# Moving more of the weight staging, and the beta-bias products, beside the routing groups

A Trainium2 kernel in raw Bass, reviewed for correctness before it was run.

## The reference

~~~python
import numpy as np
import jax
import jax.numpy as jnp
def _softmax(x, axis=-1):
    return jax.nn.softmax(x, axis=axis)
def _gelu(x):
    return jax.nn.gelu(x, approximate=True)
def _silu(x):
    return jax.nn.silu(x)
def _sigmoid(x):
    return jax.nn.sigmoid(x)
def _layernorm(x, axis=-1, eps=1e-05):
    m = jnp.mean(x, axis=axis, keepdims=True)
    v = jnp.var(x, axis=axis, keepdims=True)
    return (x - m) / jnp.sqrt(v + eps)
def _scatter_add(tgt, idx, src, axis=0):
    return tgt.at[idx].add(src)
def _segment_sum(src, seg, n):
    return jax.ops.segment_sum(src, seg, n)
kernel_name = 'mk_gnn_ffn_d1_gnn_r8_df852d'
def setup_inputs(seed: int=0):
    np.random.seed(seed)
    _w = jnp.asarray
    def _rec_inputs():
        import jax
        import jax.numpy as jnp
        _gk = jax.random.key(seed)
        x = -0.0001884 + 1 * jax.random.normal(jax.random.fold_in(_gk, 1), (12500, 256), jnp.float32)
        _s = jax.random.randint(jax.random.fold_in(_gk, 2), (100000,), 0, 12500, jnp.int32)
        _d = jax.random.randint(jax.random.fold_in(_gk, 3), (100000,), 0, 12500, jnp.int32)
        _loop = jnp.arange(12500, dtype=jnp.int32)
        src = jnp.concatenate([_s, _d, _loop])
        dst = jnp.concatenate([_d, _s, _loop])
        _o = jnp.argsort(dst, stable=True)
        src = src[_o]
        dst = dst[_o]
        edge_weight = -0.000423496 + 0.100023 * jax.random.normal(jax.random.fold_in(_gk, 12), (212500,), jnp.float32)
        return (x, src, dst, edge_weight)
    x, src, dst, edge_weight = _rec_inputs()
    def _L0_gnn_setup():
        import jax, jax.numpy as jnp
        import numpy as np
        BLOCK_DIMS = [8] * 32
        def _mask_indices():
            d = sum(BLOCK_DIMS)
            mask = np.ones((d, d), dtype=np.int8)
            off = 0
            for b in BLOCK_DIMS:
                mask[off:off + b, off:off + b] = 0
                off += b
            rows, cols = np.nonzero(mask)
            return (d, rows.astype(np.int32), cols.astype(np.int32))
        key = jax.random.key(seed)
        k1, k2 = jax.random.split(key)
        d, rows, cols = _mask_indices()
        N = 62500
        X = jax.random.normal(k1, (N, d), dtype=jnp.float32)
        w_est = 0.1 * jax.random.normal(k2, (rows.shape[0],), dtype=jnp.float32)
        return {'X': X, 'w_est': w_est, 'rows': jnp.asarray(rows), 'cols': jnp.asarray(cols)}
    _L0_gnn_all = _L0_gnn_setup()
    _L0_gnn_in = {k: v for k, v in _L0_gnn_all.items() if k in ()}
    del _L0_gnn_all
    def _L0_ffn_setup():
        import jax, jax.numpy as jnp
        import numpy as np
        E = 8
        K = 2
        D = 256
        H = 512
        DOUT = 256
        EPS = 1e-05
        key = jax.random.key(seed)
        ks = jax.random.split(key, 9)
        s = 0.02
        return {'x': jax.random.normal(ks[0], (4, 1024, D), jnp.float32), 'gamma': 1.0 + 0.05 * jax.random.normal(ks[1], (D,), jnp.float32), 'beta': 0.05 * jax.random.normal(ks[2], (D,), jnp.float32), 'Wr': 0.01 * jax.random.normal(ks[3], (D, E), jnp.float32), 'br': jnp.zeros((E,), jnp.float32), 'W1': s * jax.random.normal(ks[4], (E, D, H), jnp.float32), 'b1': s * jax.random.normal(ks[5], (E, H), jnp.float32), 'W2': s * jax.random.normal(ks[6], (E, H, DOUT), jnp.float32), 'b2': s * jax.random.normal(ks[7], (E, DOUT), jnp.float32)}
    _L0_ffn_all = _L0_ffn_setup()
    _L0_ffn_in = {k: v for k, v in _L0_ffn_all.items() if k in ('gamma', 'beta', 'Wr', 'br', 'W1', 'b1', 'W2', 'b2')}
    del _L0_ffn_all
    return {'x': x, 'src': src, 'dst': dst, 'edge_weight': edge_weight, 'L0_ffn_gamma': _L0_ffn_in['gamma'], 'L0_ffn_beta': _L0_ffn_in['beta'], 'L0_ffn_Wr': _L0_ffn_in['Wr'], 'L0_ffn_br': _L0_ffn_in['br'], 'L0_ffn_W1': _L0_ffn_in['W1'], 'L0_ffn_b1': _L0_ffn_in['b1'], 'L0_ffn_W2': _L0_ffn_in['W2'], 'L0_ffn_b2': _L0_ffn_in['b2']}
def reference(x, src, dst, edge_weight, L0_ffn_gamma, L0_ffn_beta, L0_ffn_Wr, L0_ffn_br, L0_ffn_W1, L0_ffn_b1, L0_ffn_W2, L0_ffn_b2):
    import jax
    import jax.numpy as jnp
    def _L0_gnn_ref(X, w_est, rows, cols):
        import jax, jax.numpy as jnp
        import numpy as np
        BLOCK_DIMS = [8] * 32
        def _mask_indices():
            d = sum(BLOCK_DIMS)
            mask = np.ones((d, d), dtype=np.int8)
            off = 0
            for b in BLOCK_DIMS:
                mask[off:off + b, off:off + b] = 0
                off += b
            rows, cols = np.nonzero(mask)
            return (d, rows.astype(np.int32), cols.astype(np.int32))
        d = X.shape[1]
        W = jnp.zeros((d, d), dtype=X.dtype).at[rows, cols].set(w_est)
        return X @ W
    def _L0_ffn_ref(x, gamma, beta, Wr, br, W1, b1, W2, b2):
        import jax, jax.numpy as jnp
        import numpy as np
        E = 8
        K = 2
        D = 256
        H = 512
        DOUT = 256
        EPS = 1e-05
        mu = jnp.mean(x, axis=-1, keepdims=True)
        var = jnp.mean(jnp.square(x - mu), axis=-1, keepdims=True)
        xn = (x - mu) * jax.lax.rsqrt(var + EPS) * gamma + beta
        logits = jnp.einsum('bsd,de->bse', xn, Wr) + br
        top_vals, top_idx = jax.lax.top_k(logits, K)
        w = jax.nn.softmax(top_vals, axis=-1)
        w_full = jnp.einsum('bsk,bske->bse', w, jax.nn.one_hot(top_idx, E, dtype=w.dtype))
        y = jnp.zeros(x.shape[:-1] + (DOUT,), x.dtype)
        for e in range(E):
            h = jax.nn.gelu(jnp.einsum('bsd,dh->bsh', xn, W1[e]) + b1[e], approximate=False)
            y_e = jnp.einsum('bsh,hd->bsd', h, W2[e]) + b2[e]
            y = y + y_e * w_full[..., e, None]
        return y
    x = x + _L0_gnn_ref(_layernorm(x, axis=-1), edge_weight, src, dst)
    x = x + _L0_ffn_ref(_layernorm(x, axis=-1)[None], L0_ffn_gamma, L0_ffn_beta, L0_ffn_Wr, L0_ffn_br, L0_ffn_W1, L0_ffn_b1, L0_ffn_W2, L0_ffn_b2)[0]
    return x
_drawn_inputs = setup_inputs
def setup_inputs(seed=0):
    import zlib
    import numpy as np
    out = dict(_drawn_inputs(seed))
    spreads = {'L0_ffn_br': (0.0, 0.1)}
    factors = {'L0_ffn_gamma': 5.996, 'L0_ffn_beta': 5.055, 'L0_ffn_b1': 8.0, 'L0_ffn_b2': 4.26}
    for name, (base, spread) in spreads.items():
        noise = np.random.default_rng([zlib.crc32(name.encode()), seed]).standard_normal(out[name].shape)
        drawn = base * np.exp(spread * noise) if base else spread * noise
        out[name] = jnp.asarray(drawn.astype(out[name].dtype))
    for name, factor in factors.items():
        out[name] = (out[name] * factor).astype(out[name].dtype)
    return out
~~~

## The kernel before

This version passed the check below.

Parts that the change does not touch are left out, as marked.

~~~python
import numpy as np
import concourse.bass as bass
from concourse import mybir
from contextlib import ExitStack
F32 = mybir.dt.float32
F32R = mybir.dt.float32r
BF16 = mybir.dt.bfloat16
I32 = mybir.dt.int32
U32 = mybir.dt.uint32
ALU = mybir.AluOpType
ACT = mybir.ActivationFunctionType
AX = mybir.AxisListType
P = 128
N, D = 12500, 256
NEDGE = 212500
E, H = 8, 512
EPS = 1e-5
KD, KH = D // P, H // P
EROWS, ECOLS = 125, NEDGE // 125
EBLK = -(-ECOLS // P)
ELAST = ECOLS - (EBLK - 1) * P
EPARTS = ((0, 112), (112, EROWS))
EHALF = ((0, 7 * P), (7 * P, ECOLS))
ROW0 = 9
PICK = 8
ROUNDS = -(-EBLK * EROWS // PICK)
G = 7
TILES = -(-N // P)
GROUPS = TILES // G
PARTS = ((0, 4), (4, G))
PAIRS = [(s, min(s + 2, G)) for s in range(0, G, 2)]
NP = len(PAIRS)
LAST = N - (TILES - 1) * P
PAIR = 2 * P
NPAIR = (2 * N - E) // PAIR + E
CAP = (TILES + 2) * P
SPARE = 2
TABLE = NPAIR + 7
SLOTS = E * CAP + SPARE * P
META = 4
ROW = D + META
OUT_ROWS = N + PAIR
PIECES = E * KD
WHOLE = 2 * PIECES
BESIDE = 12
FIRST_BESIDE = 2
WBUFS = 5
MIDDLE = PIECES + WBUFS
WBUF = [n % 2 if n < BESIDE else (n - BESIDE) % WBUFS for n in range(WHOLE)]
ZB = 2
MB = 4
YB = 4
UN = 4
RZ = 3
TAIL = UN + NPAIR % UN
def wait_from(engine, sem, value):
    if not isinstance(value, int) or value > 0:
        engine.wait_ge(sem, value)
def used(g, q):
    return NP * g + max(q - 1, 0)
def turn_of(n):
    return sum(WBUF[m] == WBUF[n] for m in range(n))
def last_user(n):
    return max((m for m in range(n) if WBUF[m] == WBUF[n]), default=-1)
def wait_apart(engine, sem, value, apart):
    engine.wait_ge(sem, value)
    engine.sem_inc(apart, 1)
X_STEPS = 26
STATS_STEPS = 26
ROUTE_STEPS = 16
PLACE_STEPS = 10
def experts(nc, engine, tile_expert, i):
    _, numbers = nc.values_load_multi_w_load_instructions(
        tile_expert[0:1, bass.ds(UN * i, 8)], engines=(engine.engine,), min_val=0, max_val=E - 1,
        skip_runtime_bounds_check_because="the table is cut off at the last expert")
    return numbers
class Steps:
    def __init__(self, engine, sem, start):
# ... lines 79 to 82 left out
    def wait(self, apart=None):
        self.engine.wait_ge(self.sem, self.start + self.n)
        if apart is not None:
            self.engine.sem_inc(apart, 1)
    def then(self, ins):
        self.did(ins)
        self.wait()
def build(nc, x, src, dst, edge_weight, gamma, beta, Wr, br, W1, b1, W2, b2, out):
    ctx = ExitStack()
    with ctx:
        def sb(name, shape, dt):
            return ctx.enter_context(nc.sbuf_tensor(name, shape, dt))
        def sem(name):
            return ctx.enter_context(nc.semaphore(name))
        slots = nc.dram_tensor("slots", [SLOTS, ROW], F32, kind="Internal").ap()
        w1 = sb("w1", [P, E, 2, KD, H], F32R)
        w1h, w1l = w1[:, :, 0, :, :], w1[:, :, 1, :, :]
        w2h = sb("w2h", [P, E, KH, D], F32R)
        w2l = sb("w2l", [P, E, KH, D], F32R)
        ident = sb("ident", [P, P], F32)
        ones = sb("ones", [P, P], F32)
# ... lines 104 to 178 left out
        def front(name, shape, dt):
            return front_ctx.enter_context(nc.sbuf_tensor(name, shape, dt))
# ... lines 181 to 183 left out
        XG = G * D
# ... lines 185 to 196 left out
        ECT = EBLK * EROWS
# ... lines 198 to 223 left out
        psum = ctx.enter_context(nc.psum_tensor("psum", [P, 8, 512], F32))
# ... lines 225 to 310 left out
        def _(sp):
            load_edges(sp, src, 0)
            sp.dma_start(wr[:, :, :], Wr.rearrange("(k p) e -> p k e", p=P)).then_inc(small_in, 16)
            with nc.allow_non_contiguous_dma(reason="two values a partition"):
                sp.dma_start(gam[:, :], gamma.rearrange("(k p) -> p k", p=P)).then_inc(small_in, 16)
                sp.dma_start(bet[:, :], beta.rearrange("(k p) -> p k", p=P)).then_inc(small_in, 16)
            sp.dma_start(brb[:, :], br.rearrange("(a e) -> a e", a=1).to_broadcast([P, E])).then_inc(small_in, 16)
            sp.wait_ge(block_turned, EBLK)
            def load_x(g, b, h, full=True):
                lo, hi = PARTS[h]
                if full or h == 0:
                    sp.dma_start(xg[b][:, lo:hi, :], x_tiled[:, bass.ds(g * G + lo, hi - lo), :]).then_inc(x_in[b][h], 16)
                else:
                    sp.dma_start(xg[b][:, lo:hi - 1, :], x_tiled[:, g * G + lo:g * G + hi - 1, :]).then_inc(x_in[b][h], 16)
                    sp.dma_start(xg[b][0:LAST, G - 1, :], x[(TILES - 1) * P:N, :]).then_inc(x_in[b][h], 16)
            def turn_over(g, b, load=True, full=True):
                for h, (lo, hi) in enumerate(PARTS):
                    sp.wait_ge(g_added, NP * g + (hi + 1) // 2)
# ... lines 329 to 332 left out
            w2_pieces = W2.rearrange("(i u) (k p) d -> i u k p d", u=2, p=P)
            def load_w(n):
                m = last_user(n)
                if m >= 0:
                    sp.wait_ge(w_low, m + 1)
                    if m >= PIECES:
                        sp.wait_ge(w_read, m - PIECES + 1)
                i, u, k = (n % PIECES) // 4, (n // 2) % 2, n % 2
                if n < PIECES:
                    sp.dma_start(wst[WBUF[n]].rearrange("p (k d) -> p k d", k=2),
                                 w2_pieces[i:i + 1, u, 2 * k:2 * k + 2, :, :].rearrange("a k p d -> p (a k) d")).then_inc(stage_in[WBUF[n]], 16)
                else:
                    sp.dma_start(wst[WBUF[n]], w1_pieces[i:i + 1, u, k, :, :].rearrange("a p h -> p (a h)")).then_inc(stage_in[WBUF[n]], 16)
            for h in range(2):
                load_x(0, 0, h)
            sp.wait_ge(table_ready, 1)
            for h in range(2):
                load_x(1, 1, h)
            for u in range(2):
                turn_over(u, u)
            with nc.allow_non_contiguous_dma(reason="a column for each expert and block"):
                sp.dma_start(b1raw[:, :], b1.rearrange("e (k p) -> p (e k)", p=P)).then_inc(b1_in, 16)
            for n in range(2):
                load_w(n)
            for g in range(2, GROUPS - 3):
                turn_over(g, g % 2)
                load_w(g)
            turn_over(GROUPS - 3, 1, full=False)
            load_w(GROUPS - 3)
            turn_over(GROUPS - 2, 0, load=False)
            sp.wait_ge(xT_mm, NP * GROUPS)
            for n in range(BESIDE, BESIDE + WBUFS):
                load_w(n)
            lo, hi = PARTS[1]
            sp.wait_ge(g_added, NP * GROUPS)
            sp.dma_start(out_tiled[:, (GROUPS - 1) * G:(GROUPS - 1) * G + lo, :], x1g[:, 0:lo, :]).then_inc(x1_out[0], 16)
            sp.dma_start(out_tiled[:, (GROUPS - 1) * G + lo:TILES - 1, :], x1g[:, lo:G - 1, :]).then_inc(x1_out[1], 16)
            sp.dma_start(out[(TILES - 1) * P:N, :], x1g[0:LAST, G - 1, :]).then_inc(x1_out[1], 16)
            for n in range(BESIDE + WBUFS, WHOLE):
                load_w(n)
            sp.wait_ge(s_const, 4)
            sp.dma_start(out[N:OUT_ROWS, :].rearrange("(n p) d -> p n d", p=P), filler[:, :, 0:D]).then_inc(filled, 16)
            sp.dma_start(slots[E * CAP:SLOTS, :].rearrange("(n p) d -> p n d", p=P), filler[:, :, :]).then_inc(filled, 16)
            sp.wait_ge(tables_ready, 1)
            for e in range(E):
                r = sp.value_load(tail_i[0:1, e:e + 1], min_val=0, max_val=E * CAP)
                sp.dma_start(slots[bass.ds(r, PAIR), :].rearrange("(n p) d -> p n d", p=P), filler[:, :, :]).then_inc(filled, 16)
            for b in range(2):
                for h in range(2):
                    sp.wait_ge(x_in[b][h], 16 * GROUPS // 2 + 16 * (b + h == 2))
            sp.wait_ge(filled, 16 * (E + 2))
            for b in range(RZ):
                sp.wait_ge(sent[b], 16 * 2 * G * len(range(b, GROUPS, RZ)))
            sp.wait_ge(w_low, WHOLE)
            sp.wait_ge(w_read, PIECES)
            def pair_row(i, u):
                return sp.value_load(tile_i[0:1, 1, bass.ds(UN * i + u, 1)], min_val=0, max_val=SLOTS - PAIR)
            def load_z(r, u):
                sp.dma_start(zin[u % ZB][:, :, :], slots[bass.ds(r, PAIR), :].rearrange("(p n) d -> p n d", n=2)).then_inc(z_in[u % ZB], 16)
            for h in range(2):
                sp.wait_ge(x1_out[h], 16 * (GROUPS + h))
            for u in range(ZB):
                load_z(pair_row(0, u), u)
# ... lines 396 to 409 left out
        def _(pool):
# ... lines 411 to 415 left out
            for n in range(2):
                pool.iota(filler[:, n, D:D + 1], pattern=[[0, 1]], base=N + n * P, channel_multiplier=1, allow_small_or_imprecise_dtypes=True)
            pool.memset(ident[:, :], 0.0).then_inc(s_const, 1)
            pool.memset(onesb[:, :], 1.0)
# ... lines 420 to 426 left out
            pool.memset(table[:, :, :], 0.0)
            pool.iota(first_no[:, :], pattern=[[0, 1]], base=1 - ROW0 * ECOLS, channel_multiplier=1, allow_small_or_imprecise_dtypes=True)
            pool.memset(score, 0.0).then_inc(score_zeroed, 1)
            pool.memset(running[:, :, 1:G + 1], 1.0)
# ... lines 431 to 437 left out
            pool.iota(rowok[:, :], pattern=[[0, 1]], base=0, channel_multiplier=1, allow_small_or_imprecise_dtypes=True)
            pool.iota(tok[:, :], pattern=[[P, G]], base=0, channel_multiplier=1, allow_small_or_imprecise_dtypes=True).then_inc(s_const, 1)
            pool.wait_ge(block_turned, EBLK)
            pool.memset(table_id[:, :, :], 0.0).then_inc(scratch_ready, 1)
# ... lines 442 to 449 left out
            with pool.If(most > PICK):
                with pool.Fori(1, ROUNDS) as r:
                    with pool.If(most > PICK * r):
                        fetch(r)
            def send(g, b, full=True):
                wait_apart(pool, routed, g + 1, pool_passed)
                for s in range(G):
# ... lines 457 to 462 left out
            def scatter_add(i, u):
                j = UN * i + u
                apart = 16 if isinstance(i, int) and i < 2 else pool.value_load(turn_i[0:1, bass.ds(j, 1)], min_val=0, max_val=16)
                for c in range(YB):
                    if c != u and (c < u or not isinstance(i, int) or i > 0):
                        for n in range(2):
                            wait_apart(pool, y_out[c][n], 16 * (i if c < u else i - 1) + apart, pool_passed)
                wait_apart(pool, yid_ready, j + 1, pool_passed)
                for n in range(2):
# ... lines 472 to 474 left out
            for h in range(2):
                pool.wait_ge(x1_out[h], 16 * (GROUPS + h))
            pool.wait_ge(filled, 16 * (E + 2))
            pool.wait_ge(turns_ready, 1)
# ... lines 479 to 490 left out
        def _(pe):
# ... lines 492 to 494 left out
            for i in range(EBLK):
                if i % 7 == 0:
                    pe.wait_ge(keys_ready, i // 7 + 1)
                m = P if i < EBLK - 1 else ELAST
                nc.tensor.transpose(bank[i // 4][0:m, (i % 4) * P:(i % 4) * P + EROWS],
                                    key_raw[:, i * P:i * P + m], ident[0:EROWS, 0:EROWS]).then_inc(block_turned, 1)
            pe.wait_ge(block_out, 4)
            pe.wait_ge(n_edge_ready, 1)
            nc.tensor.transpose(bank[5][0:1, 0:P], n_edge[:, :], ident[:, :]).then_inc(n_edge_turned, 1)
            pe.wait_ge(wrg_ready, 1)
            for k in range(KD):
                last = nc.tensor.matmul(bank[6][:, 0:E], betb[:, k, :], wr[:, k, :], start=(k == 0), stop=(k == KD - 1))
            last.then_inc(lbias_mm, 1)
            pe.wait_ge(n_max_ready, 1)
            most = pe.value_load(n_max[0:1, 0:1], min_val=0, max_val=ECT)
            def picks(r):
                pe.wait_ge(diag_ready, r + 1)
                for q in range(2):
                    nc.tensor.matmul(bank[q], ones[:, :], diag_key[:, 4 * q:4 * q + 4, :].rearrange("p j n -> p (j n)"), start=True, stop=True)
                    last = nc.tensor.matmul(bank[2 + q], ones[:, :], diag_no[:, 4 * q:4 * q + 4, :].rearrange("p j n -> p (j n)"), start=True, stop=True)
                last.then_inc(rows_ready, 1)
                for j in range(PICK):
                    pe.wait_ge(hot_ready, PICK * r + j + 1)
                    for m in range(KD):
                        last = nc.tensor.matmul(bank[4 * (1 - j % 2) + m], hot_s[j % 2][:, m * P:(m + 1) * P],
                                                hot_d[j % 2].rearrange("p a n -> p (a n)"), start=True, stop=True)
                    last.then_inc(new_ready, 1)
            picks(0)
            with pe.If(most > PICK):
# ... lines 524 to 526 left out
            def turn(pair, source, target):
                for a, s in enumerate(range(*pair)):
                    for k in range(KD):
                        last = nc.tensor.transpose(target[:, a * D + k * P:a * D + (k + 1) * P], source[:, s, k * P:(k + 1) * P], ident[:, :])
                return last
            def turn_x(g, q):
                pe.wait_ge(xn_ready, G * g + PAIRS[q][1])
                turn(PAIRS[q], xn, bank[q % 2]).then_inc(xT_mm, 1)
            def edge_product(g, q):
                pe.wait_ge(xT_ready, NP * g + q + 1)
                wait_from(pe, g_added, used(g, q))
                for a in range(PAIRS[q][1] - PAIRS[q][0]):
                    for k in range(KD):
                        last = nc.tensor.matmul(bank[2 + q % 2][:, a * D:(a + 1) * D], xT[q % 2][:, a * D + k * P:a * D + (k + 1) * P], table[:, k, :],
                                                start=(k == 0), stop=(k == KD - 1))
                last.then_inc(g_ready, 1)
            def turn_z(g, q, b):
                pe.wait_ge(z_ready, G * g + PAIRS[q][1])
                turn(PAIRS[q], zg[b], bank[4 + q % 2]).then_inc(zT_mm, 1)
            def logits(g, q):
                pe.wait_ge(zT_ready, NP * g + q + 1)
                for a, s in enumerate(range(*PAIRS[q])):
                    for k in range(KD):
                        last = nc.tensor.matmul(bank[6][:, s * E:(s + 1) * E], zT[q % 2][:, a * D + k * P:a * D + (k + 1) * P], wrg[:, k, :],
                                                start=(k == 0), stop=(k == KD - 1))
                last.then_inc(logits_ready, 1)
            def ranks(g):
                pe.wait_ge(chosen_ready, g + 1)
                o = bank[7][:, 0:G * E].rearrange("p (e s) -> p e s", e=E)
                nc.tensor.matmul(o, before[:, :], chosen[:, :, 1:G + 1], start=True, stop=False)
                nc.tensor.matmul(o, onesb[:, :], earlier[:, :, 0:G],
                                 start=False, stop=True).then_inc(rank_ready, 1)
            def group(g, b, x_side=True, z_side=True, older=True):
                if x_side:
                    turn_x(g, 0)
                    turn_x(g, 1)
                    edge_product(g, 0)
                    turn_x(g, 2)
                    turn_x(g, 3)
                if older:
                    ranks(g - 2)
                if x_side:
                    edge_product(g, 1)
                if z_side:
                    turn_z(g - 1, 0, (g - 1) % RZ)
                    turn_z(g - 1, 1, (g - 1) % RZ)
                    logits(g - 1, 0)
                for q in range(2, NP):
                    if x_side:
                        edge_product(g, q)
                    if z_side:
                        turn_z(g - 1, q, (g - 1) % RZ)
                        logits(g - 1, q - 1)
                if z_side:
                    logits(g - 1, NP - 1)
            group(0, 0, z_side=False, older=False)
            group(1, 1, older=False)
            for g in range(2, GROUPS):
                group(g, g % 2)
            group(GROUPS, 0, x_side=False)
            ranks(GROUPS - 1)
            pe.wait_ge(routed, GROUPS)
            nc.tensor.matmul(bank[6][:, 0:E], onesb[:, :], earlier[:, :, G], start=True, stop=True).then_inc(count_mm, 1)
            for n in range(PIECES):
                e, k = n // KD, n % KD
                pe.wait_ge(stage_in[WBUF[PIECES + n]], 16 * turn_of(PIECES + n) + 16)
                for hb in range(KH):
                    last = nc.tensor.matmul(bank[7][:, KH * e + hb:KH * e + hb + 1], wst[WBUF[PIECES + n]][:, hb * P:(hb + 1) * P], bet[:, k:k + 1],
                                            start=(n == 0 and hb == 0), stop=(n == PIECES - 1 and hb == KH - 1))
                last.then_inc(w_read, 1)
            pe.wait_ge(tables_ready, 1)
            pe.wait_ge(w_low, WHOLE)
            def turn_pair(i, u):
                j, b = UN * i + u, u % 2
                pe.wait_ge(z_in[u % ZB], 16 * (UN // ZB) * i + 16 * (u // ZB) + 16)
                wait_from(pe, xl_ready, j - 1)
                for k in range(KD):
                    for n in range(2):
                        last = nc.tensor.transpose(bank[b][:, k * PAIR + n * P:k * PAIR + (n + 1) * P], zin[u % ZB][:, n, k * P:(k + 1) * P], ident[:, :])
                last.then_inc(zx_mm, 1)
            def up(i, u):
                j, b = UN * i + u, u % 2
                pe.wait_ge(w_staged, j + 1)
                pe.wait_ge(xl_ready, j + 1)
                for q in range(2):
                    wait_from(pe, h_ready, 2 * (j - 2) + q + 1 if isinstance(i, int) else 2 * j + q - 3)
                    for m in range(2):
                        hb = 2 * q + m
                        for k in range(KD):
                            for w, xs in ((0, xh), (1, xh), (0, xl)):
                                last = nc.tensor.matmul(bank[2 + 2 * b + q][:, m * PAIR:(m + 1) * PAIR], w1s[b][:, w, k, hb * P:(hb + 1) * P],
                                                        xs[b][:, k * PAIR:(k + 1) * PAIR], start=(k == 0 and w == 0 and xs is xh),
                                                        stop=(k == KD - 1 and xs is xl))
                    last.then_inc(h_mm, 1)
            def down(i, u, e):
                j, b = UN * i + u, u % 2
                wait_from(pe, y_added, j - 1)
                for n in range(2):
                    for k in range(KH):
                        if n == 0 and k % 2 == 0:
                            pe.wait_ge(hl_ready, 2 * j + k // 2 + 1)
                        for hs, ws in ((hh[b], w2h), (hh[b], w2l), (hl[b], w2h)):
                            last = nc.tensor.matmul(bank[6 + b][:, n * D:(n + 1) * D], hs[:, k * PAIR + n * P:k * PAIR + (n + 1) * P],
                                                    ws[:, bass.ds(e, 1), k, :].rearrange("p a h -> p (a h)"),
                                                    start=(k == 0 and ws is w2h and hs is hh[b]), stop=(k == KH - 1 and hs is hl[b]))
                last.then_inc(y_mm, 1)
            def pair_step(i, u, es, left=UN):
                if left > 2:
# ... lines 635 to 652 left out
        def _(dve):
# ... lines 654 to 668 left out
            for k in range(KD):
                v.tensor_scalar(wrg[:, k, :], wr[:, k, :], gam[:, k:k + 1], None, ALU.mult)
                last = v.tensor_scalar(betb[:, k, :], ones[:, :], bet[:, k:k + 1], None, ALU.mult)
            last.then_inc(wrg_ready, 1)
            dve.wait_ge(block_out, 4)
            dve.wait_ge(scratch_ready, 1)
# ... lines 675 to 705 left out
            def x_scales(g, b, loads=1, first=False):
                t = Steps(dve, x_step, X_STEPS * g)
                for s in range(G):
                    for h, (lo, hi) in enumerate(PARTS):
                        if s == lo:
                            dve.wait_ge(x_in[b][h], 8 * (g - b) + 16 * (loads if h == 1 else 1))
                    t.did(v.bn_stats(bn6[:, 1, s, :], xg[b][:, s, :]))
                    yield
# ... lines 714 to 795 left out
            v.tensor_tensor(lbias[:, :], bank[6][:, 0:E], brb[:, :], ALU.add).then_inc(lbias_ready, 1)
            def low(n):
                e, k = (n % PIECES) // KD, n % KD
                dve.wait_ge(w_high, n + 1)
# ... lines 800 to 802 left out
                else:
                    v.scalar_tensor_tensor(out=w1l[:, e, k, :], in0=wst[WBUF[n]], scalar=gam[:, k:k + 1], in1=w1h[:, e, k, :].bitcast(F32),
                                           op0=ALU.mult, op1=ALU.subtract).then_inc(w_low, 1)
            def route(g, b, full=True):
                t = Steps(dve, route_step, ROUTE_STEPS * g)
                dve.wait_ge(logits_ready, NP * g + NP)
# ... lines 809 to 875 left out
            def group(g, b, first=False, last=False, loads=1):
                t = Steps(dve, stats_step, STATS_STEPS * g)
                scales = iter(()) if last else x_scales(g + 1, 1 - b, loads)
                router = iter(()) if first else route(g - 1, (g - 1) % RZ)
                places = iter(()) if g < 2 else place(g - 2, (g - 2) % RZ)
                def fill(steps):
                    next(steps, None)
# ... lines 883 to 897 left out
                def stats(q):
                    dve.wait_ge(g_added, NP * g + q + 1)
                    for s in range(*PAIRS[q]):
                        t.did(v.bn_stats(bn6[:, 0, s, :], x1g[:, s, :]))
                        for _ in range(6 if q < 2 else 2):
                            fill(scales)
                add(0)
# ... lines 905 to 912 left out
                for s in range(G):
                    t.did(v.bn_aggr(mv[:, 0, s, :], bn6[:, 0, s, :]))
                fill(scales)
                fill(router)
                t.wait()
                t.did(v.tensor_scalar(var_u[:, 0, :], mv[:, 0, :, 1], 1.0 + EPS, EPS * EPS, ALU.mult, ALU.add))
                fill(scales)
                fill(router)
                for _ in rsqrt(t, 0):
                    fill(scales)
                    fill(router)
                t.wait()
                shifts(0, z_scale_ready)
                for _ in scales:
                    pass
                for _ in router:
                    pass
                assert t.n == STATS_STEPS, t.n
                if g > FIRST_BESIDE:
                    low(g - FIRST_BESIDE - 1)
            group(0, 0, first=True)
            group(1, 1)
            for g in range(2, GROUPS - 2):
                group(g, g % 2)
            group(GROUPS - 2, 0, loads=2)
            group(GROUPS - 1, 1, last=True)
            for _ in place(GROUPS - 2, (GROUPS - 2) % RZ):
                pass
            for n in range(BESIDE - 1, MIDDLE):
                low(n)
            for _ in route(GROUPS - 1, (GROUPS - 1) % RZ, full=False):
                pass
            for _ in place(GROUPS - 1, (GROUPS - 1) % RZ):
                pass
            t = Steps(dve, count_step, 0)
            dve.wait_ge(count_mm, 1)
            t.then(v.tensor_copy(cnt[:, :], bank[6][:, 0:E]))
            t.did(v.tensor_tensor(tail_i[:, :], cnt[0:1, :], base_e[0:1, :], ALU.add))
            t.then(v.tensor_scalar(cnt_i[:, :], cnt[:, :], float(PAIR - 1), None, ALU.add))
            t.then(v.tensor_scalar(tiles_i[:, :], cnt_i[:, :], 8, None, ALU.arith_shift_right))
            t.then(v.tensor_copy(tiles_f[:, :], tiles_i[:, :]))
            t.did(v.tensor_tensor_scan(out=ends[:, :], data0=ones[:, 0:E], data1=tiles_f[:, :], initial=0.0, op0=ALU.mult, op1=ALU.add))
            t.did(v.tensor_scalar(jump[:, :], tiles_f[:, :], float(-PAIR), float(CAP), ALU.mult, ALU.add))
            t.then(v.tensor_scalar(tile_row[:, :], iota_d[:, 0:TABLE], float(PAIR), None, ALU.mult))
            for e in range(E):
                t.did(v.scalar_tensor_tensor(out=tile_e[:, :], in0=iota_d[:, 0:TABLE], scalar=ends[:, e:e + 1], in1=tile_e[:, :], op0=ALU.is_ge, op1=ALU.add))
                t.then(v.tensor_scalar(tmp_t[:, :], iota_d[:, 0:TABLE], ends[:, e:e + 1], jump[:, e:e + 1], ALU.is_ge, ALU.mult))
                t.then(v.tensor_tensor(tile_row[:, :], tile_row[:, :], tmp_t[:, :], ALU.add))
            v.tensor_scalar(tile_i[:, 0, :], tile_e[0:1, :], float(E - 1), None, ALU.min)
            v.tensor_scalar(tile_i[:, 1, :], tile_row[0:1, :], float(E * CAP), None, ALU.min).then_inc(tables_ready, 1)
            t = Steps(dve, turn_step, 0)
            t.then(v.scalar_tensor_tensor(out=since[:, :], in0=tile_e[0:1, :], scalar=float(-CAP), in1=tile_row[0:1, :], op0=ALU.mult, op1=ALU.add))
            t.then(v.scalar_tensor_tensor(out=since[:, :], in0=tile_e[0:1, :], scalar=float(E), in1=since[:, :], op0=ALU.is_lt, op1=ALU.mult))
            v.tensor_scalar(turn_i[:, :], since[:, :], float((YB - 1) * PAIR), 16.0, ALU.is_lt, ALU.mult).then_inc(turns_ready, 1)
            def meta(i, u):
# ... lines 968 to 999 left out
                v.tensor_tensor(ysum[b][:, :].rearrange("p (n d) -> p n d", n=2), bank[6 + b].rearrange("p (n d) -> p n d", n=2),
                                b2all[:, bass.ds(e, 1), :].to_broadcast([P, 2, D]), ALU.add).then_inc(y_added, 1)
            def pair_step(i, u, es, left=UN):
                if left > 2:
                    x_low(i, u + 2)
                    w_stage(i, u + 2, es[u + 2])
                if left > 1:
                    h_low(i, u + 1, 0)
                if left > 2:
                    meta(i, u + 2)
                if left > 1:
                    h_low(i, u + 1, 1)
                y_rows(i, u)
                y_bias(i, u, es[u])
            for n in range(MIDDLE, WHOLE):
                low(n)
            dve.wait_ge(w_read, PIECES)
            dve.wait_ge(b1_in, 16)
            v.tensor_tensor(b1T[:, :], bank[7][:, 0:E * KH], b1raw[:, :], ALU.add).then_inc(bias_ready, 1)
            dve.wait_ge(w_low, WHOLE)
            dve.wait_ge(tables_ready, 1)
            es = experts(nc, dve, tile_i[:, 0, :], 0)
            w_stage(0, 0, es[0])
            w_stage(0, 1, es[1])
            x_low(0, 0)
            x_low(0, 1)
            meta(0, 0)
            meta(0, 1)
            dve.wait_ge(b2_in, 16)
            for q in range(2):
                h_low(0, 0, q)
            for u in range(UN):
                pair_step(0, u, es)
            with dve.Fori(1, NPAIR // UN - 1) as i:
                es = experts(nc, dve, tile_i[:, 0, :], i)
                for u in range(UN):
                    pair_step(i, u, es)
# ... lines 1037 to 1040 left out
        def _(act):
            def copy(out_, in_):
                return nc.scalar.activation(out_, in_, ACT.Copy)
            load_edges(act, dst, 1)
            act.wait_ge(s_const, 4)
# ... lines 1046 to 1048 left out
            for q in range(4):
                hi = min(4 * q + 4, EBLK)
                act.wait_ge(block_turned, hi)
                full = hi - 4 * q - (1 if q == 3 else 0)
                bv = bank[q].rearrange("p (b r) -> p b r", b=4)
                ins = copy(tv[:, 4 * q:4 * q + full, :], bv[:, 0:full, 0:EROWS])
# ... lines 1055 to 1057 left out
            act.wait_ge(small_in, 64)
            def high(n):
                e, k = (n % PIECES) // KD, n % KD
                act.wait_ge(stage_in[WBUF[n]], 16 * turn_of(n) + 16)
                if n < PIECES:
                    copy(w2h[:, e, 2 * k:2 * k + 2, :].rearrange("p k d -> p (k d)"), wst[WBUF[n]]).then_inc(w_high, 1)
                else:
                    nc.scalar.activation(w1h[:, e, k, :], wst[WBUF[n]], ACT.Copy, scale=gam[:, k:k + 1]).then_inc(w_high, 1)
            def x_norm(g, s, b):
                wait_from(act, xT_mm, NP * (g - 1) + s // 2 + 1)
                nc.scalar.activation(xn[:, s, :], xg[b][:, s, :], ACT.Identity, scale=rs[:, 1, s:s + 1],
                                     bias=shift[:, 1, s:s + 1]).then_inc(xn_ready, 1)
            def z_norm(g, s, b):
                nc.scalar.activation(zg[b][:, s, 0:D], x1g[:, s, :], ACT.Identity, scale=rs[:, 0, s:s + 1],
                                     bias=shift[:, 0, s:s + 1]).then_inc(z_ready, 1)
            def width(q):
                return (PAIRS[q][1] - PAIRS[q][0]) * D
            def x_copy(g, q):
                act.wait_ge(xT_mm, NP * g + q + 1)
# ... lines 1077 to 1081 left out
                copy(zT[q % 2][:, 0:width(q)], bank[4 + q % 2][:, 0:width(q)]).then_inc(zT_ready, 1)
            def exp_gap(g):
                act.wait_ge(gap_ready, g + 1)
                nc.scalar.activation(egap[:, :], gap[:, :], ACT.Exp).then_inc(egap_ready, 1)
            def group(g, b, x_side=True, z_side=True, older=True):
                if x_side:
                    act.wait_ge(x_scale_ready, g + 1)
                    for s in range(3):
                        x_norm(g, s, b)
                    x_copy(g, 0)
                    x_norm(g, 3, b)
                    x_norm(g, 4, b)
                    x_copy(g, 1)
                    x_norm(g, 5, b)
                    x_norm(g, 6, b)
                    x_copy(g, 2)
                if older:
                    exp_gap(g - 2)
                if z_side:
                    act.wait_ge(z_scale_ready, g)
                    wait_from(act, sent[(g - 1) % RZ], 16 * 2 * G * ((g - 1) // RZ))
                    for s in range(4):
                        z_norm(g - 1, s, (g - 1) % RZ)
                    z_copy(g - 1, 0)
                if x_side:
                    x_copy(g, 3)
                if z_side:
                    z_norm(g - 1, 4, (g - 1) % RZ)
                    z_norm(g - 1, 5, (g - 1) % RZ)
                    z_copy(g - 1, 1)
                    z_norm(g - 1, 6, (g - 1) % RZ)
                    z_copy(g - 1, 2)
                    z_copy(g - 1, 3)
            act.wait_ge(table_ready, 1)
            group(0, 0, z_side=False, older=False)
            group(1, 1, older=False)
            for g in range(2, GROUPS):
                group(g, g % 2)
                high(g - FIRST_BESIDE)
            group(GROUPS, 0, x_side=False)
            for n in range(BESIDE, MIDDLE):
                high(n)
            exp_gap(GROUPS - 1)
            for n in range(MIDDLE, WHOLE):
                high(n)
            nc.scalar.activation(first_gelu[:, :], ident[:, 0:1], ACT.Gelu)
            def x_high(i, u):
                j, b = UN * i + u, u % 2
                act.wait_ge(zx_mm, j + 1)
                wait_from(act, h_mm, 2 * (j - 1))
                copy(xh[b][:, :], bank[b]).then_inc(xh_ready, 1)
            def gelu(i, u, q, e):
                j, b = UN * i + u, u % 2
                act.wait_ge(h_mm, 2 * j + q + 1)
                wait_from(act, hl_ready, 2 * j + q - 1)
                for m in range(2):
                    hb = 2 * q + m
                    ins = nc.scalar.activation(hact[q][:, m * PAIR:(m + 1) * PAIR], bank[2 + 2 * b + q][:, m * PAIR:(m + 1) * PAIR], ACT.Gelu,
                                               bias=b1T[:, bass.ds(KH * e + hb, 1)])
                ins.then_inc(h_ready, 1)
            def h_high(i, u, q):
# ... lines 1143 to 1158 left out
            def pair_step(i, u, es, left=UN):
                if left > 2:
                    x_high(i, u + 2)
                if not (isinstance(i, int) and i == 0 and u == 0):
                    y_scale(i, u - 1)
                if left > 1:
                    hidden(i, u + 1, es[u + 1])
            act.wait_ge(tables_ready, 1)
            act.wait_ge(bias_ready, 1)
            es = experts(nc, act, tile_i[:, 0, :], 0)
            x_high(0, 0)
# ... lines 1170 to 1181 left out
_INS = ['x', 'src', 'dst', 'edge_weight', 'L0_ffn_gamma', 'L0_ffn_beta', 'L0_ffn_Wr', 'L0_ffn_br', 'L0_ffn_W1', 'L0_ffn_b1',
        'L0_ffn_W2', 'L0_ffn_b2']
def kernel(**inputs):
# ... lines 1185 to 1188 left out
    for name in _INS:
        a = np.ascontiguousarray(inputs[name])
        arrays[f"in_{name}_dram"] = a
        args.append(nc.dram_tensor(f"in_{name}_dram", a.shape, mybir.dt.from_np(a.dtype), kind="ExternalInput").ap())
    args.append(nc.dram_tensor("out_0_dram", (OUT_ROWS, D), F32, kind="ExternalOutput").ap())
# ... lines 1194 to 1197 left out
~~~

## The change

The kernel splits W1 and W2 into high and low parts through small staging buffers while the 14 node groups run. This version stages two pieces per group instead of one, so 24 of the 32 pieces are finished beside the groups and 8 are left for afterwards. The W1·beta products that feed the hidden bias are taken on TensorE as each W1 piece passes. They go to their own columns of PSUM bank 7, one column per (k, expert, block), and VectorE adds the two k halves to `b1raw` at the end.

~~~diff
--- before.py
+++ after.py
@@ -41,12 +41,14 @@
 ROW = D + META
 OUT_ROWS = N + PAIR
 PIECES = E * KD
 WHOLE = 2 * PIECES
-BESIDE = 12
 FIRST_BESIDE = 2
+BESIDE = 2 * (GROUPS - FIRST_BESIDE)
 WBUFS = 5
-MIDDLE = PIECES + WBUFS
+MIDDLE = BESIDE + WBUFS
+def beside(g):
+    return range(2 * (g - FIRST_BESIDE), 2 * (g - FIRST_BESIDE) + 2) if FIRST_BESIDE <= g < GROUPS else ()
 WBUF = [n % 2 if n < BESIDE else (n - BESIDE) % WBUFS for n in range(WHOLE)]
 ZB = 2
 MB = 4
 YB = 4
@@ -351,25 +353,29 @@
             for u in range(2):
                 turn_over(u, u)
             with nc.allow_non_contiguous_dma(reason="a column for each expert and block"):
                 sp.dma_start(b1raw[:, :], b1.rearrange("e (k p) -> p (e k)", p=P)).then_inc(b1_in, 16)
-            for n in range(2):
+            for n in beside(FIRST_BESIDE):
                 load_w(n)
             for g in range(2, GROUPS - 3):
                 turn_over(g, g % 2)
-                load_w(g)
+                for n in beside(g + 1):
+                    load_w(n)
             turn_over(GROUPS - 3, 1, full=False)
-            load_w(GROUPS - 3)
+            for n in beside(GROUPS - 2):
+                load_w(n)
             turn_over(GROUPS - 2, 0, load=False)
+            for n in beside(GROUPS - 1):
+                load_w(n)
             sp.wait_ge(xT_mm, NP * GROUPS)
-            for n in range(BESIDE, BESIDE + WBUFS):
+            for n in range(BESIDE, MIDDLE):
                 load_w(n)
             lo, hi = PARTS[1]
             sp.wait_ge(g_added, NP * GROUPS)
             sp.dma_start(out_tiled[:, (GROUPS - 1) * G:(GROUPS - 1) * G + lo, :], x1g[:, 0:lo, :]).then_inc(x1_out[0], 16)
             sp.dma_start(out_tiled[:, (GROUPS - 1) * G + lo:TILES - 1, :], x1g[:, lo:G - 1, :]).then_inc(x1_out[1], 16)
             sp.dma_start(out[(TILES - 1) * P:N, :], x1g[0:LAST, G - 1, :]).then_inc(x1_out[1], 16)
-            for n in range(BESIDE + WBUFS, WHOLE):
+            for n in range(MIDDLE, WHOLE):
                 load_w(n)
             sp.wait_ge(s_const, 4)
             sp.dma_start(out[N:OUT_ROWS, :].rearrange("(n p) d -> p n d", p=P), filler[:, :, 0:D]).then_inc(filled, 16)
             sp.dma_start(slots[E * CAP:SLOTS, :].rearrange("(n p) d -> p n d", p=P), filler[:, :, :]).then_inc(filled, 16)
@@ -555,8 +561,15 @@
                 o = bank[7][:, 0:G * E].rearrange("p (e s) -> p e s", e=E)
                 nc.tensor.matmul(o, before[:, :], chosen[:, :, 1:G + 1], start=True, stop=False)
                 nc.tensor.matmul(o, onesb[:, :], earlier[:, :, 0:G],
                                  start=False, stop=True).then_inc(rank_ready, 1)
+            def bias(n):
+                e, k = (n - PIECES) // KD, n % KD
+                pe.wait_ge(stage_in[WBUF[n]], 16 * turn_of(n) + 16)
+                for hb in range(KH):
+                    at = 64 + E * KH * k + KH * e + hb
+                    last = nc.tensor.matmul(bank[7][:, at:at + 1], wst[WBUF[n]][:, hb * P:(hb + 1) * P], bet[:, k:k + 1], start=True, stop=True)
+                last.then_inc(w_read, 1)
             def group(g, b, x_side=True, z_side=True, older=True):
                 if x_side:
                     turn_x(g, 0)
                     turn_x(g, 1)
@@ -582,19 +595,19 @@
             group(0, 0, z_side=False, older=False)
             group(1, 1, older=False)
             for g in range(2, GROUPS):
                 group(g, g % 2)
+                for n in beside(g):
+                    if n >= PIECES:
+                        bias(n)
             group(GROUPS, 0, x_side=False)
+            for n in range(BESIDE, MIDDLE):
+                bias(n)
             ranks(GROUPS - 1)
             pe.wait_ge(routed, GROUPS)
             nc.tensor.matmul(bank[6][:, 0:E], onesb[:, :], earlier[:, :, G], start=True, stop=True).then_inc(count_mm, 1)
-            for n in range(PIECES):
-                e, k = n // KD, n % KD
-                pe.wait_ge(stage_in[WBUF[PIECES + n]], 16 * turn_of(PIECES + n) + 16)
-                for hb in range(KH):
-                    last = nc.tensor.matmul(bank[7][:, KH * e + hb:KH * e + hb + 1], wst[WBUF[PIECES + n]][:, hb * P:(hb + 1) * P], bet[:, k:k + 1],
-                                            start=(n == 0 and hb == 0), stop=(n == PIECES - 1 and hb == KH - 1))
-                last.then_inc(w_read, 1)
+            for n in range(MIDDLE, WHOLE):
+                bias(n)
             pe.wait_ge(tables_ready, 1)
             pe.wait_ge(w_low, WHOLE)
             def turn_pair(i, u):
                 j, b = UN * i + u, u % 2
@@ -927,19 +940,19 @@
                     pass
                 for _ in router:
                     pass
                 assert t.n == STATS_STEPS, t.n
-                if g > FIRST_BESIDE:
-                    low(g - FIRST_BESIDE - 1)
+                for n in beside(g):
+                    low(n)
             group(0, 0, first=True)
             group(1, 1)
             for g in range(2, GROUPS - 2):
                 group(g, g % 2)
             group(GROUPS - 2, 0, loads=2)
             group(GROUPS - 1, 1, last=True)
             for _ in place(GROUPS - 2, (GROUPS - 2) % RZ):
                 pass
-            for n in range(BESIDE - 1, MIDDLE):
+            for n in range(BESIDE, MIDDLE):
                 low(n)
             for _ in route(GROUPS - 1, (GROUPS - 1) % RZ, full=False):
                 pass
             for _ in place(GROUPS - 1, (GROUPS - 1) % RZ):
@@ -1014,9 +1027,10 @@
             for n in range(MIDDLE, WHOLE):
                 low(n)
             dve.wait_ge(w_read, PIECES)
             dve.wait_ge(b1_in, 16)
-            v.tensor_tensor(b1T[:, :], bank[7][:, 0:E * KH], b1raw[:, :], ALU.add).then_inc(bias_ready, 1)
+            t.then(v.tensor_tensor(b1raw[:, :], bank[7][:, 64:64 + E * KH], b1raw[:, :], ALU.add))
+            v.tensor_tensor(b1T[:, :], bank[7][:, 64 + E * KH:64 + 2 * E * KH], b1raw[:, :], ALU.add).then_inc(bias_ready, 1)
             dve.wait_ge(w_low, WHOLE)
             dve.wait_ge(tables_ready, 1)
             es = experts(nc, dve, tile_i[:, 0, :], 0)
             w_stage(0, 0, es[0])
@@ -1096,8 +1110,10 @@
                     x_norm(g, 6, b)
                     x_copy(g, 2)
                 if older:
                     exp_gap(g - 2)
+                for n in beside(g):
+                    high(n)
                 if z_side:
                     act.wait_ge(z_scale_ready, g)
                     wait_from(act, sent[(g - 1) % RZ], 16 * 2 * G * ((g - 1) // RZ))
                     for s in range(4):
@@ -1116,9 +1132,8 @@
             group(0, 0, z_side=False, older=False)
             group(1, 1, older=False)
             for g in range(2, GROUPS):
                 group(g, g % 2)
-                high(g - FIRST_BESIDE)
             group(GROUPS, 0, x_side=False)
             for n in range(BESIDE, MIDDLE):
                 high(n)
             exp_gap(GROUPS - 1)
~~~

## The check

The check is the build for the chip, then a run in the instruction-level simulator with its race detector on. The run must end, and the outputs must be finite and agree with the reference within bounds. The ways it can end:

A. it passes
B. a data race: two accesses to the same memory (SBUF, PSUM or DRAM) that nothing orders, a PSUM bank conflict among them
C. a semaphore race: a wait that different increments can meet, or an increment or clear that is not ordered with a wait and can change what the wait sees
D. deadlock or hang: instructions wait on each other for ever, whether the build finds the cycle, the simulator stops, or the run times out
E. NaN or inf turns up in an output or on the way
F. wrong values: finite, but they differ from the reference by more than the check allows
G. a read of memory that was never written or still holds another tile's data, or an access out of bounds
H. the build refuses the kernel: no space, an operand or instruction that the hardware rules do not allow, or a check of the builder such as low-precision accumulation
I. the chip stops the program with an error

## The review, before the run

**Constants.** GROUPS = 14, NP = 4, PIECES = 16, WHOLE = 32, BESIDE = 24, MIDDLE = 29. `beside(2)` is pieces 0,1 and `beside(13)` is 22,23. W1 pieces (16 and up) now start in group 10.

**Staging buffers.** SP issues 0–1, then 2–19 for g = 2..10, then 20–21, 22–23, 24–28 and 29–31, each once. `load_w` waits `w_low >= m+1`, and `w_read >= m-15` when m is a W1 piece. Piece 18 therefore waits for low(16) and bias(16). low(m) follows high(m) through `w_high`, so all three readers are covered. Piece 16 needs `stage_in[0]` at 144 and piece 29 at 224; both match `turn_of`. Pieces 26–28, in buffers 2–4, keep the `xT_mm` wait. Safe.

**Deadlock.**
- high(beside(g)) in ACT group g needs a load issued after `turn_over(g-1)` and low(beside(g-2+1)) at the end of DVE group g-1. Neither needs ACT group g.
- bias(beside(g)) at the end of PE group g needs the same load.
- In the tail, low(24..28) needs high(24..28), which precedes `exp_gap(13)`. bias(24..28) needs only `stage_in`.

No cycle found.

**Values.** `at` runs over 64..127, and each column has start and stop set. A start clears the bank's written bits but not its data, so finished columns survive. The two matmuls in `ranks` are adjacent on PE, so no bias start falls between them. The two DVE adds each take one PSUM input, and `t.then` on `turn_step` orders the in-place `b1raw` update. The final read waits `w_read` = 16. Safe.

**SBUF.** `w1h`/`w1l` are now written from group 10. `w1` comes from `sb`, not `front`, so it should not overlap the group buffers, though the hidden views leave a little doubt.

**PSUM bank 7, the place of least trust.** `ranks` writes columns 0:56 and `place` on VectorE reads them after `rank_ready`. Before the change, the bias products began after `pe.wait_ge(routed, GROUPS)`, so every `place` read was over. Now they share the bank with live ranks. Separate columns do not help: the Trainium skill's PSUM page says TensorE and VectorE collide per bank and 32-partition quadrant, whatever the columns.

Groups 10–13: bias follows `edge_product(g, 3)`, which waits `g_added >= 4g+2`, that is, add(1) of group g. This orders bias after the `place(g-2)` read only if that read precedes add(1) in the omitted DVE lines. The position of `ranks(g-2)` before `edge_product(g, 1)` makes that plausible.

The tail lacks this cover. PE runs `ranks(12)` in `group(GROUPS, 0, x_side=False)`, then turn_z and logits for group 13, then `for n in range(BESIDE, MIDDLE): bias(n)`. DVE runs `place(GROUPS - 2, ...)` only after group 13, including low(22) and low(23). The waits between `ranks(12)` and bias(24) are:
- `z_ready` and `zT_ready`, which come from ACT after `z_scale_ready` = 14, set before `place(12)`;
- `stage_in[0]` at 208, whose load waited for `w_low >= 23` (low(22), before `place(12)`) and `w_read >= 7`.

Pieces 25–28 add nothing later than low(23). `ranks(13)`, whose `chosen_ready` wait comes from route(13) and so does follow `place(12)`, is issued after these biases. Nothing orders the `place(12)` read of bank 7 before the PE writes of bias(24..28).

In likely timing `place(12)` finishes first, because PE spends several microseconds behind ACT's z norms. A detector that needs real overlap, or that compares bytes, would pass it. One that follows semaphore order at bank level reports it. The rest of the kernel keeps banks apart at exactly that level.

A 0.34, B 0.54, C 0.02, D 0.04, E 0.01, F 0.02, G 0.02, H 0.01, I 0.00

Forecast: B.

## The result

The version failed with a data race.

~~~text
PsumBankConflict: PSUM bank conflict (core 0): PE WRITE(psum) and the earlier DVE READ(psum) both use PSUM bank 7, partitions 0-31, and nothing orders them: the earlier instruction is DVE instruction #1302 and engine PE is only synchronized with DVE instructions through #1300. Two engines may not access one 2048-byte PSUM bank within the same 32-partition quadrant at the same time, reads included and whether or not their bytes overlap (here partitions 0-127 on DVE and 0-127 on PE): the bank is one single-ported RAM per partition and the hardware does not arbitrate. On trn2 the NEFF runs to completion and NRT reports TRAINIUM_NC_ERROR_TYPE_PSUM_COLLISION (NRT_EXEC_COMPLETED_WITH_ERR, code 1004), a colliding read can return corrupted data and a colliding Activation or DVE write is mostly dropped; measured for every pairing of a PE write, an Activation read or write and a DVE read or write in one block, clean across quadrants and across banks. Order the two with a semaphore wait, or put them on different banks. (neuron-cc's scheduler fences such pairs, in a pass concourse does not run; Tile serializes the accesses to each PSUM bank.)
Prior Instruction I-6944 : DVE TensorTensor wait:S[rank_ready]>=13 out=[dt.float32@rank_set:[[56, 128], [1, 56]]] in=[dt.float32@psum_set+3584:[[4096, 128], [1, 7], [7, 8]], dt.float32@base_e_set:[[8, 128], [0, 7], [1, 8]]] op=AluOpType.add  update:S[place_step]++1
Current Instruction I-2960 :  PE Matmult wait:S[stage_in0]>=208 out=[dt.float32@psum_set+3664:[[4096, 128], [1, 1]]] in=[dt.float32@bet_set:[[2, 128], [1, 1]], dt.float32@wst_new_set:[[1024, 128], [1, 128]]] start_tensor_calc=True stop_tensor_calc=True tile_size=(128, 128) tile_position=(0, 0) 
~~~

## The repair

A later version passed the same check. Against the failing version:

~~~diff
--- before.py
+++ after.py
@@ -560,60 +560,60 @@
                 pe.wait_ge(chosen_ready, g + 1)
                 o = bank[7][:, 0:G * E].rearrange("p (e s) -> p e s", e=E)
                 nc.tensor.matmul(o, before[:, :], chosen[:, :, 1:G + 1], start=True, stop=False)
                 nc.tensor.matmul(o, onesb[:, :], earlier[:, :, 0:G],
                                  start=False, stop=True).then_inc(rank_ready, 1)
             def bias(n):
                 e, k = (n - PIECES) // KD, n % KD
                 pe.wait_ge(stage_in[WBUF[n]], 16 * turn_of(n) + 16)
                 for hb in range(KH):
-                    at = 64 + E * KH * k + KH * e + hb
-                    last = nc.tensor.matmul(bank[7][:, at:at + 1], wst[WBUF[n]][:, hb * P:(hb + 1) * P], bet[:, k:k + 1], start=True, stop=True)
+                    at = G * E + E * KH * k + KH * e + hb
+                    last = nc.tensor.matmul(bank[6][:, at:at + 1], wst[WBUF[n]][:, hb * P:(hb + 1) * P], bet[:, k:k + 1], start=True, stop=True)
                 last.then_inc(w_read, 1)
             def group(g, b, x_side=True, z_side=True, older=True):
                 if x_side:
                     turn_x(g, 0)
                     turn_x(g, 1)
                     edge_product(g, 0)
                     turn_x(g, 2)
                     turn_x(g, 3)
                 if older:
                     ranks(g - 2)
+                for n in beside(g):
+                    if n >= PIECES:
+                        bias(n)
                 if x_side:
                     edge_product(g, 1)
                 if z_side:
                     turn_z(g - 1, 0, (g - 1) % RZ)
                     turn_z(g - 1, 1, (g - 1) % RZ)
                     logits(g - 1, 0)
                 for q in range(2, NP):
                     if x_side:
                         edge_product(g, q)
                     if z_side:
                         turn_z(g - 1, q, (g - 1) % RZ)
                         logits(g - 1, q - 1)
                 if z_side:
                     logits(g - 1, NP - 1)
             group(0, 0, z_side=False, older=False)
             group(1, 1, older=False)
             for g in range(2, GROUPS):
                 group(g, g % 2)
-                for n in beside(g):
-                    if n >= PIECES:
-                        bias(n)
             group(GROUPS, 0, x_side=False)
+            ranks(GROUPS - 1)
             for n in range(BESIDE, MIDDLE):
                 bias(n)
-            ranks(GROUPS - 1)
             pe.wait_ge(routed, GROUPS)
             nc.tensor.matmul(bank[6][:, 0:E], onesb[:, :], earlier[:, :, G], start=True, stop=True).then_inc(count_mm, 1)
+            pe.wait_ge(tables_ready, 1)
             for n in range(MIDDLE, WHOLE):
                 bias(n)
-            pe.wait_ge(tables_ready, 1)
             pe.wait_ge(w_low, WHOLE)
             def turn_pair(i, u):
                 j, b = UN * i + u, u % 2
                 pe.wait_ge(z_in[u % ZB], 16 * (UN // ZB) * i + 16 * (u // ZB) + 16)
                 wait_from(pe, xl_ready, j - 1)
                 for k in range(KD):
                     for n in range(2):
                         last = nc.tensor.transpose(bank[b][:, k * PAIR + n * P:k * PAIR + (n + 1) * P], zin[u % ZB][:, n, k * P:(k + 1) * P], ident[:, :])
                 last.then_inc(zx_mm, 1)
@@ -1022,20 +1022,20 @@
                     meta(i, u + 2)
                 if left > 1:
                     h_low(i, u + 1, 1)
                 y_rows(i, u)
                 y_bias(i, u, es[u])
             for n in range(MIDDLE, WHOLE):
                 low(n)
             dve.wait_ge(w_read, PIECES)
             dve.wait_ge(b1_in, 16)
-            t.then(v.tensor_tensor(b1raw[:, :], bank[7][:, 64:64 + E * KH], b1raw[:, :], ALU.add))
-            v.tensor_tensor(b1T[:, :], bank[7][:, 64 + E * KH:64 + 2 * E * KH], b1raw[:, :], ALU.add).then_inc(bias_ready, 1)
+            t.then(v.tensor_tensor(b1raw[:, :], bank[6][:, G * E:G * E + E * KH], b1raw[:, :], ALU.add))
+            v.tensor_tensor(b1T[:, :], bank[6][:, G * E + E * KH:G * E + 2 * E * KH], b1raw[:, :], ALU.add).then_inc(bias_ready, 1)
             dve.wait_ge(w_low, WHOLE)
             dve.wait_ge(tables_ready, 1)
             es = experts(nc, dve, tile_i[:, 0, :], 0)
             w_stage(0, 0, es[0])
             w_stage(0, 1, es[1])
             x_low(0, 0)
             x_low(0, 1)
             meta(0, 0)
             meta(0, 1)
~~~

## Which parts matter

Each of these was run through the same check:

- only the part of the repair at lines 569 to 570 (from `at = 64 + E * KH * k + KH * e + hb`) of the failing version: failed with a data race ("PsumBankConflict: PSUM bank conflict (core 0): DVE READ(psum) and the earlier PE WRITE(psum) both use PSUM bank 6, partitions 0-31, and nothing orders them: the earlier instruction is PE instruction #651 and engine DVE is only synchronized with PE instructions through #643. Two engines may not access one 2048-byte PSUM bank within the same 32-partition quadrant at the same time, reads included and whether or not their bytes overlap (here partitions 0-127 on PE and 0-127 on DVE): the bank is one single-ported RAM per partition and the hardware does not ar")
- only the part of the repair at lines 599 to 610 (from `for n in beside(g):`) of the failing version: deadlocked ("DeadlockException: Deadlock detected! / simulate(): machine quiescent with 39 timeline(s) still parked — deadlock: /   core 0 I-1093: parked on SemWait { wait: SyncWait { sync_type: semaphore, id: 161, ant_name: Some("routed"), wait_mode: sem_ge_imm, wait_value: Some(11), wait_reg: None }, receive_overhead_ns: 8 }")
- the repair without its part at lines 581 to 581 (from `if x_side:`) of the failing version: deadlocked ("DeadlockException: Deadlock detected! / simulate(): machine quiescent with 39 timeline(s) still parked — deadlock: /   core 0 I-1093: parked on SemWait { wait: SyncWait { sync_type: semaphore, id: 161, ant_name: Some("routed"), wait_mode: sem_ge_imm, wait_value: Some(11), wait_reg: None }, receive_overhead_ns: 8 }")
- the repair without its part at lines 599 to 610 (from `for n in beside(g):`) of the failing version: failed with a data race ("PsumBankConflict: PSUM bank conflict (core 0): DVE READ(psum) and the earlier PE WRITE(psum) both use PSUM bank 6, partitions 0-31, and nothing orders them: the earlier instruction is PE instruction #659 and engine DVE is only synchronized with PE instructions through #651. Two engines may not access one 2048-byte PSUM bank within the same 32-partition quadrant at the same time, reads included and whether or not their bytes overlap (here partitions 0-127 on PE and 0-127 on DVE): the bank is one single-ported RAM per partition and the hardware does not ar")
- the repair without its part at lines 1031 to 1032 (from `t.then(v.tensor_tensor(b1raw[:, :], bank[7][:, 64:64 + E * KH], b1raw[`) of the failing version: read memory that it had not written, or went out of bounds ("RuntimeError: Attempt to read data for psum tensor psum (id: 1) accessed memory that's uninitialized")
- only the part of the repair at lines 581 to 581 (from `if x_side:`) of the failing version: failed with a data race, as before

## Why

The fault is where the tail biases stand in PSUM bank 7. PE runs `group(GROUPS, 0, x_side=False)`, then `for n in range(BESIDE, MIDDLE): bias(n)`, and only then `ranks(GROUPS - 1)`. Bank 7 also holds the ranks, which VectorE reads in `place`.

The message can be counted out.
- The DVE read waits `S[rank_ready]>=13`. Each `ranks` call increments once, so this is the read of ranks(12).
- The PE matmul waits `S[stage_in0]>=208`. Twelve earlier pieces use buffer 0, so 16·12 + 16 = 208 is piece 24.
- Its output starts at 3664 = 7·512 + 80. That is column 64 + KH·4, the first column of bias(24).

BESIDE is 24, so bias(24) is the first tail bias. Its wait is met by SP's load of piece 24, which waited for low(22) through `w_low`. On DVE, low(22) and low(23) end group 13, and `place(GROUPS - 2, ...)` follows. "Synchronized … through #1300" against a read at #1302 fits low(22), low(23) and then the read; the instruction numbering itself is not printed. No other wait on PE before bias(24) reaches past that point, so the read and the write are unordered. Separate columns do not matter, since the conflict is per bank and quadrant.

The repair needs several parts together.

**Bank.** Lines 569 to 570 and 1031 to 1032 move the products to bank 6, columns 56 to 119, and move VectorE's final read with them. Without the second, VectorE reads bank 7 columns that nothing wrote; that run stopped on uninitialised PSUM.

The write side of the bank change alone fails. At the end of a group the biases follow the last `logits` on PE, while `route` reads bank 6 after that `logits_ready`. The gap #651 to #643 is eight instructions, which fits two pieces of KH matmuls each. With the old end-of-group calls kept beside the rest of the repair, the gap is again eight (#659 to #651).

**Place in the group.** Line 581 puts the biases after `ranks(g - 2)`. That waits `chosen_ready`, so route(g-2) is done with bank 6, and logits(g-1) are not yet written. In bank 7 the same place would meet the live place(g-2). The run with only line 581 still raced, but it kept the old tail too, so it does not single this place out.

**Tail.** Lines 599 to 610 drop the end-of-group calls and put `ranks(GROUPS - 1)` before bias(24..28), behind the last logits reader. They also put `tables_ready` before bias(29..31), behind VectorE's copy of the counts from bank 6. No run separates these three edits.

The two deadlocked runs have no bias for pieces 16 to 23. SP's load of piece 18 comes while PE is still in its groups and waits `w_read` ≥ 1. The only biases left stand after all groups on PE. ACT's high(18), in group 11, waits for that load; DVE's low(18), at the end of group 11, waits for high(18); place(10) comes in group 12. So `routed` stops short of 11, as the tool says. This concerns the staging loop and not the race.

The repair is a cure: the bias writes now sit behind waits that cover the bank's readers.

A smaller change looks possible: keep bank 7 and run bias(24..28) after `pe.wait_ge(routed, GROUPS)` (not run). Moving `ranks(GROUPS - 1)` up alone would leave place(13) reading bank 7 beside them (not run). The failing run reported nothing for biases 16 to 23; the omitted DVE lines that order them are not shown.

## On a chip

Yes, if the two accesses overlap in time: the PSUM page and the tool's message both say such a pair raises `PSUM_COLLISION` (status 1004) and can corrupt the read, here the ranks from which `place` works. No semaphore rules the overlap out, but no run shown tells whether it would occur at the timing of a chip.

## The review in hindsight

The forecast was right, and on the exact pair. The deciding step was listing every wait on PE between `ranks(12)` and bias(24) and placing each one's source on DVE: "whose load waited for `w_low >= 23` (low(22), before `place(12)`)". The message names the same wait, `S[stage_in0]>=208`, and the same read behind `rank_ready` 13. It also refused separate columns as a defence.

The weak point was confidence. It gave B only 0.54 because "a detector that needs real overlap, or that compares bytes, would pass it". The check prints that engine PE "is only synchronized with DVE instructions through #1300", so it follows order and not timing. The review's own remark that the rest of the kernel keeps banks apart at that level already pointed there.

## What to carry to other kernels

When work moves earlier on TensorE, list every VectorE and ScalarE access to its PSUM bank that the old position waited out, and find the wait that now orders each one. Disjoint columns give no protection: bank and quadrant decide. Check the tail separately from the steady loop, since a wait that covers the trips may not exist after the last one. Moving the data to another bank does not end the check: the new bank has its own readers, as the bank 6 race of the partial repair showed, and its own accumulation groups, whose written bits a `start` there would clear.
